# A change to a kernel

A Trainium2 kernel in raw Bass. Each change is traced through the code before it is run; then its result is given, and at the end why.

## The inputs

The reference program's inputs, by name, type and shape:

~~~text
x: float32 [64, 128, 256]
ctx_1024: float32 [64, 128, 256]
L0_xattn_W_q: float32 [256, 256]
L0_xattn_b_q: float32 [256]
L0_xattn_W_k: float32 [256, 256]
L0_xattn_b_k: float32 [256]
L0_xattn_W_v: float32 [256, 256]
L0_xattn_b_v: float32 [256]
L0_xattn_W_out: float32 [256, 256]
L0_xattn_b_out: float32 [256]
L0_ffn_W1: float32 [8, 256, 1024]
L0_ffn_b1: float32 [8, 1024]
L0_ffn_W2: float32 [8, 512, 256]
L0_ffn_b2: float32 [8, 256]
L0_ffn_Wr: float32 [256, 8]
L0_ffn_br: float32 [8]
~~~

## The kernel

This version passes the check below. Parts that the changes do not touch are left out, as marked.

~~~python
from contextlib import ExitStack
import concourse.bass as bass
from concourse import mybir
F32 = mybir.dt.float32
F32R = mybir.dt.float32r
BF16 = mybir.dt.bfloat16
I32 = mybir.dt.int32
U32 = mybir.dt.uint32
ALU = mybir.AluOpType
ACT = mybir.ActivationFunctionType
AX_X = mybir.AxisListType.X
P = 128
D = 256
KC = D // P
H = 16
DH = D // H
E = 8
TOPK = 2
F = 512
FC = F // P
EPS = 1e-5
SCALE = DH ** -0.5
GB = 4
LB = 8
HC = 4
NCH = H // HC
TERMS_Q = (0, 0, 1, 1, 0, 2)
TERMS_K = (0, 1, 0, 1, 2, 0)
SCG = 16 * GB * TOPK
NSTK = 2 * len(TERMS_Q)
KS = len(TERMS_Q) * DH
ROW = 272
TOK, GATE = D, D + 1
C_ID, C_TRI, C_ONE, C_I8, C_BASE, C_THR, C_BLK, C_T8, C_P, C_END = 0, 128, 256, 384, 392, 400, 464, 608, 672, 673
def sizes(NB):
    T = NB * P
    REG = T + P
    NBLK = (T * TOPK + E * (P - 1)) // P
    return T, REG, NBLK
def moe_layer(nc, x, ctx_in, wqT, wkT, wvT, woT, bq, bk, bv, bo, w1, b1, w2, b2, wr, br, cst, out):
    NB = x.shape[0]
    T, REG, NBLK = sizes(NB)
    NI = NB // LB
    assert NB % LB == 0 and NI >= 3
    xs = nc.dram_tensor("routed_rows", (E * REG + P, ROW), F32, kind="Internal").ap()
    assert NB // GB == E * KC
    w1p = [nc.dram_tensor(f"w1_{n}_dram", (E * D, 2 * F), F32, kind="Internal").ap() for n in ("hi", "lo")]
    outer = ExitStack()
    with outer:
        def sem(name):
            return outer.enter_context(nc.semaphore(name))
        bank = [outer.enter_context(nc.psum_tensor(f"bank{i}", [P, 512], F32)) for i in range(8)]
        consts = outer.enter_context(nc.sbuf_tensor("consts", [P, C_END], F32))
        cm = outer.enter_context(nc.sbuf_tensor("routed_before", [P, GB + 1, E], BF16))
        ones_bf = outer.enter_context(nc.sbuf_tensor("ones_bf", [P, P], BF16))
# ... lines 56 to 61 left out
def attention(nc, sem, bank, consts, ident, ones_bf, cm, s_const, s_carry, NB, NI, REG, xs,
              x, ctx_in, wqT, wkT, wvT, woT, bq, bk, bv, bo, wr, br, w1, w1p, cst, out):
    parts_dram = nc.dram_tensor("qk_parts_dram", (2, 3, KC, P, GB * P), BF16, kind="Internal").ap()
    def real(i, j):
        return not isinstance(i, int) or 0 <= LB * i + j < NB
    def count(i, j, per=1, done=None):
        return i * (LB * per) + (j * per + (per if done is None else done))
    def groups(i, j, per=1):
        return i * (LB // GB * per) + (j // GB + 1) * per
    def batch(i, j):
        return i * LB + j
    def group(i, j):
        return i * (LB // GB) + j // GB
    with ExitStack() as ctx:
        def sb(name, shape, dt):
            return ctx.enter_context(nc.sbuf_tensor(name, shape, dt))
# ... lines 78 to 103 left out
        qst = [sb(f"q_stack{i}", [P, H, GB * P], BF16) for i in range(2)]
        kst = [sb(f"k_stack{i}", [P, H, GB * P], BF16) for i in range(2)]
        va = sb("v_ones", [P, LB, H, 32], F32)
        mx = sb("row_max", [P, 2, H], F32)
# ... lines 108 to 127 left out
        mx8 = sb("top_vals", [P, GB, 8], F32)
        ix8 = sb("top_idx", [P, GB, 8], U32)
        ixf = sb("top_idx_f", [P, GB, TOPK], F32)
        oh = sb("onehot", [P, GB, TOPK, E], F32)
# ... lines 132 to 165 left out
        s_rk = sem("rank_done"); s_tp = sem("rank_read"); s_dsel = sem("dest_sel_done"); s_dstf = sem("dest_f_done")
        s_route = sem("routing_done"); s_zero = sem("v_zeroed"); s_ones = sem("ones_set"); s_sc = sem("rows_scattered"); s_free = sem("row_buffers_free")
        s_took = {"sp": sem("sp_waits_taken"), "dve": sem("dve_waits_taken"), "pool": sem("pool_waits_taken")}
        block = ctx.enter_context(nc.Block())
        def take(eng, name):
            eng.sem_inc(s_took[name], 1)
        def run(eng, slot, before):
            before()
            for j in range(LB):
                slot(0, j)
            with eng.Fori(1, NI - 1) as i:
                for j in range(LB):
                    slot(i, j)
            for j in range(LB):
                slot(NI - 1, j)
            for j in range(GB + 1):
                slot(NI, j)
        PROJ = {1: (("qk", 0), ("v", 0), ("qk", 1), ("v", 1)), 2: (("qk", 2), ("qk", 3), ("v", 2), ("v", 3))}
        def ahead(i, j, point, qk, v, xt):
            q, g1 = j % GB, (j // GB + 1) * GB
            if q in PROJ and real(i, g1):
                kind, n = PROJ[q][point]
                if kind == "qk":
                    qk(i, g1, n)
                else:
                    v(i, g1 + n)
            if q == 3 and point % 2 == 0 and real(i, g1 + GB):
                xt(i, g1 + GB + point // 2)
            if q == 0 and point % 2 == 0 and real(i, g1):
                xt(i, g1 + 2 + point // 2)
        def first_group(qk, v):
            for q in (1, 2):
                for kind, n in PROJ[q]:
                    if kind == "qk":
                        qk(0, 0, n)
                    else:
                        v(0, n)
        @block.sync
        def _(sp):
            def load_x(i, j):
                q = j % GB
                if real(i, j - GB):
                    sp.wait_ge(s_xn, groups(i, j - GB, 2) - (1 if q < 2 else 0))
                sp.dma_start(x_in[:, q, :], x[batch(i, j)]).then_inc(s_ldx[q], 16)
            def load_c(i, j):
                q = j % GB
                if real(i, j - GB):
                    sp.wait_ge(s_xT, count(i, j - GB))
                sp.dma_start(c_in[:, q, :], ctx_in[batch(i, j)]).then_inc(s_ldc[q], 16)
            def store_parts(i, j, o):
                w, c = o // KC, o % KC
                sp.wait_ge(s_p0, groups(i, j, 4) - 3 + o)
                sp.dma_start(parts_dram[w, 0, c], parts[:, o, 0, :]).then_inc(s_prt[w], 16)
                sp.wait_ge(s_p2, groups(i, j, 4) - 3 + o)
                sp.dma_start(parts_dram[w, 1:3, c].rearrange("t p n -> p t n"), parts[:, o, 1:3, :]).then_inc(s_prt[w], 16)
            def load_stack(i, j, w):
                par = (j // GB) % 2
                if real(i, j - 2 * GB):
                    sp.wait_ge(s_st, count(i, j - 2 * GB + GB - 1, NCH))
                    take(sp, "sp")
                stack, terms = ((qst, TERMS_Q), (kst, TERMS_K))[w]
                sp.wait_ge(s_prt[w], groups(i, j, 16 * 2 * KC))
                for s, part in enumerate(terms):
                    sp.dma_start(stack[par][DH * s:DH * (s + 1), :, :],
                                 parts_dram[w, part].rearrange("c (h d) n -> d (c h) n", d=DH)).then_inc(s_stk, 16)
# ... lines 231 to 249 left out
            def slot(i, j):
# ... lines 251 to 279 left out
                if real(i, j):
                    sp.wait_ge(s_mT, count(i, j))
                    for part in range(2):
                        sp.dma_start(qst[(j // GB) % 2][KS + part:KS + part + 1, :, q * P:(q + 1) * P],
                                     nmT[H * part:H * (part + 1), j % 2, :]).then_inc(s_mrow[j % 2], 16)
                if q == 1 and real(i, g1):
# ... lines 286 to 295 left out
        def _(pe):
            mm = nc.tensor.matmul
            def split3(dst, a_hi, a_lo, b_hi, b_lo):
                n = len(a_hi)
                for c in range(n):
                    mm(dst, a_hi[c], b_hi[c], start=(c == 0), stop=False)
                    mm(dst, a_hi[c], b_lo[c], start=False, stop=False)
                    last = mm(dst, a_lo[c], b_hi[c], start=False, stop=(c == n - 1))
                return last
# ... lines 305 to 318 left out
            def qk_proj(i, j, o):
                if o == 0:
                    pe.wait_ge(s_xl, count(i, j + GB - 1))
                elif o < 3:
                    pe.wait_ge(s_v, count(i, j + o - 1))
                else:
                    pe.wait_ge(s_ev, groups(i, j, 4) - 4 + o)
                w, c0, src = (0 if o < 2 else 1), (o % 2) * P, (0 if o < 2 else KC)
                split3(bank[5][:, :],
                       [w_hi[:, w, c, c0:c0 + P] for c in range(KC)], [w_lo[:, w, c, c0:c0 + P] for c in range(KC)],
                       [t_hi[:, src + c, :] for c in range(KC)], [t_lo[:, src + c, :] for c in range(KC)]
                       ).then_inc(s_qk, 1)
            def v_proj(i, j):
                q = j % GB
                if q < 3:
                    pe.wait_ge(s_ev, groups(i, j, 4) - (3, 2, 0)[q])
                else:
                    pe.wait_ge(s_v, count(i, j - 1))
                sl = slice(q * P, (q + 1) * P)
                split3(bank[5][:, 0:D],
                       [t_hi[:, KC + c, sl] for c in range(KC)], [t_lo[:, KC + c, sl] for c in range(KC)],
                       [w_hi[:, 2, c, :] for c in range(KC)], [w_lo[:, 2, c, :] for c in range(KC)]
                       ).then_inc(s_vm, 1)
            def scores(i, j, c):
                par, sl = (j // GB) % 2, slice((j % GB) * P, (j % GB + 1) * P)
                if c == 0 and j % GB == 0:
                    pe.wait_ge(s_stk, groups(i, j, 16 * NSTK))
                if c >= 2 or real(i, j - 1):
                    pe.wait_ge(s_mx, count(i, j, NCH, c - 1))
                for r in range(HC):
                    h = HC * c + r
                    last = mm(bank[c % 2][:, r * P:(r + 1) * P], qst[par][0:KS, h, sl], kst[par][0:KS, h, sl],
                              start=True, stop=True)
                last.then_inc(s_s, 1)
            def scores_T(i, j, c):
                par, sl = (j // GB) % 2, slice((j % GB) * P, (j % GB + 1) * P)
                if c == 0:
                    pe.wait_ge(s_mrow[j % 2], i * (LB // 2 * 32) + (j // 2 + 1) * 32)
                if c >= 2 or real(i, j - 1):
                    pe.wait_ge(s_exp, count(i, j, NCH, c - 1))
                for r in range(HC):
                    h = HC * c + r
                    last = mm(bank[2 + c % 2][:, r * P:(r + 1) * P], kst[par][0:KS + 2, h, sl],
                              qst[par][0:KS + 2, h, sl], start=True, stop=True)
                last.then_inc(s_st, 1)
            def pv(i, j, c):
                pe.wait_ge(s_exp, count(i, j, NCH, c + 1))
                if c == 0:
                    pe.wait_ge(s_v, count(i, j))
                    if real(i, j - 1):
                        pe.wait_ge(s_cu, count(i, j - 1))
                for r in range(HC):
                    last = mm(bank[4][32 * r:32 * r + 32, c * P:(c + 1) * P], va[:, j % LB, HC * c + r, :],
                              pT[:, c, r * P:(r + 1) * P], start=True, stop=True)
                last.then_inc(s_pv, 1)
            def bank6_read(i, j, *readers):
                for s, lag in readers:
                    if real(i, j - lag):
                        pe.wait_ge(s, count(i, j - lag))
                        break
            def before():
# ... lines 380 to 391 left out
                pe.wait_ge(s_bo, 1)
                pe.wait_ge(s_ones, 3)
            def slot(i, j):
                q = j % GB
# ... lines 396 to 466 left out
            def xT_hi(i, j):
                q = j % GB
                act.wait_ge(s_xT, count(i, j))
                if q == 0 and real(i, j - 1):
                    act.wait_ge(s_vm, count(i, j - 1))
                nc.scalar.activation(t_hi[:, :, q * P:(q + 1) * P],
                                     bank[5][:, :].rearrange("p (c n) -> p c n", c=4), ACT.Copy).then_inc(s_xh, 1)
            def qk_out(i, j, o):
                if o == 0 and real(i, j - GB):
                    act.wait_ge(s_p2, groups(i, j - GB, 4))
                act.wait_ge(s_qk, groups(i, j, 4) - 3 + o)
                nc.scalar.activation(rem[:, o, :], bank[5][:, :], ACT.Identity, bias=bqk[:, o:o + 1]).then_inc(s_ev, 1)
            def part1(i, j, o):
                act.wait_ge(s_r, groups(i, j, 4) - 3 + o)
                nc.scalar.activation(parts[:, o, 1, :], rem[:, o, :], ACT.Copy).then_inc(s_p1, 1)
            def v_rows(i, j):
                act.wait_ge(s_vm, count(i, j))
                if real(i, j - LB):
                    act.wait_ge(s_pv, count(i, j - LB, NCH))
                nc.scalar.activation(va[:, j % LB, :, 0:DH], bank[5][:, 0:D].rearrange("p (h d) -> p h d", h=H),
                                     ACT.Copy).then_inc(s_v, 1)
            def ln1_norm(i, j):
                act.wait_ge(s_rs1, groups(i, j, 2) - (1 if j % GB == 0 else 0))
                for h in range(2):
                    if real(i, j + h - GB):
                        act.wait_ge(s_xT, count(i, j + h - GB))
                    last = nc.scalar.activation(xn[:, j % GB + h, :], x_in[:, j % GB + h, :], ACT.Identity,
                                                bias=nb1[:, h:h + 1], scale=rs1[:, h:h + 1])
                last.then_inc(s_xn, 1)
            def exps(i, j, c):
                act.wait_ge(s_st, count(i, j, NCH, c + 1))
                if real(i, j - 1):
                    act.wait_ge(s_pv, count(i, j - 1, NCH, c + 1))
                nc.scalar.activation(pT[:, c, :], bank[2 + c % 2][:, :], ACT.Exp, scale=SCALE).then_inc(s_exp, 1)
# ... lines 501 to 525 left out
                    if real(i, jj - LB):
                        act.wait_ge(s_free, count(i, jj - LB) + LB)
                    nc.scalar.activation(xr[:, jj % LB, 0:D], x2[:, jj % 2, :], ACT.Identity,
                                         bias=nb2[:, jj % 2:jj % 2 + 1], scale=rs2[:, jj % 2:jj % 2 + 1]).then_inc(s_n2, 1)
                if q == 3 and real(i, j):
                    act.wait_ge(s_w1c, groups(i, j, 16))
                    nc.scalar.activation(w1ch.bitcast(F32R), w1c, ACT.Copy).then_inc(s_w1h, 1)
                if real(i, j - 2):
                    act.wait_ge(s_t2, count(i, j - 2))
                    if real(i, j - 3):
                        act.wait_ge(s_out, count(i, j - 3))
                    nc.scalar.activation(ch[:].rearrange("p c n -> p (c n)"), bank[7][:, 0:D], ACT.Copy).then_inc(s_ch, 1)
                ahead(i, j, 1, qk_out, v_rows, xT_hi)
                if q == 1 and real(i, g1):
                    part1(i, g1, 0)
                if q == 2 and real(i, g1):
                    part1(i, g1, 2)
                if real(i, j - 1):
                    exps(i, j - 1, 3)
                if real(i, j):
                    act.wait_ge(s_mt, count(i, j))
                    if real(i, j - 2):
                        act.wait_ge(s_mrow[j % 2], i * (LB // 2 * 32) + (j // 2) * 32)
                    nc.scalar.activation(nmT[:, j % 2, :], bank[6][0:2 * H, 0:P // 2].bitcast(BF16),
                                         ACT.Copy).then_inc(s_mT, 1)
                ahead(i, j, 2, qk_out, v_rows, xT_hi)
                if real(i, j - 3):
                    act.wait_ge(s_t3, count(i, j - 3))
                    if real(i, j - 4):
                        act.wait_ge(s_lg, count(i, j - 4))
                    nc.scalar.activation(nT[:].rearrange("p c n -> p (c n)"), bank[6][:, 0:D], ACT.Copy).then_inc(s_nT, 1)
                if real(i, j - 1):
                    act.wait_ge(s_pv, count(i, j - 1, NCH))
                    if real(i, j - 2):
                        act.wait_ge(s_t1, count(i, j - 2))
                    nc.scalar.activation(cu[:].rearrange("p c n -> p (c n)"), bank[4][:, :], ACT.Copy).then_inc(s_cu, 1)
                if q == 2 and real(i, g1):
                    part1(i, g1, 3)
                if q == 1 and real(i, g1):
                    part1(i, g1, 1)
                if q == 3 and real(i, j - 4):
                    act.wait_ge(s_gd, groups(i, j - 4))
                    nc.scalar.activation(ge[:], gd[:], ACT.Exp).then_inc(s_ge, 1)
                ahead(i, j, 3, qk_out, v_rows, xT_hi)
                if q in (1, 2) and real(i, g1 + GB):
                    ln1_norm(i, g1 + GB + 2 * (q - 1))
            run(act, slot, before)
        @block.vector
        def _(dve):
            V = nc.vector
            def ln1_stats(i, j):
                n = groups(i, j, 2) - (1 if j % GB == 0 else 0)
                for h in range(2):
                    dve.wait_ge(s_ldx[j % GB + h], groups(i, j, 16))
                    V.bn_stats(st1[:, h, :], x_in[:, j % GB + h, :]).then_inc(s_st1, 1)
                dve.wait_ge(s_st1, 2 * n)
                if real(i, j - 2):
                    dve.wait_ge(s_rs1, n - 1)
                take(dve, "dve")
                for h in range(2):
                    V.bn_aggr(mv1[:, h, :], st1[:, h, :]).then_inc(s_mv1, 1)
                dve.wait_ge(s_mv1, 2 * n)
                V.tensor_scalar(ve1[:], mv1[:, :, 1], EPS, None, ALU.add).then_inc(s_ve1, 1)
            def xT_lo(i, j):
                q = j % GB
                dve.wait_ge(s_xh, count(i, j))
                V.tensor_tensor(t_lo[:, :, q * P:(q + 1) * P], bank[5][:, :].rearrange("p (c n) -> p c n", c=4),
                                t_hi[:, :, q * P:(q + 1) * P].bitcast(F32), ALU.subtract).then_inc(s_xl, 1)
            def remainder(i, j, o):
                n = groups(i, j, 4) - 3 + o
                if o == 0 and real(i, j - GB):
                    dve.wait_ge(s_prt[1], groups(i, j - GB, 16 * 2 * KC))
                dve.wait_ge(s_ev, n)
                V.tensor_copy(parts[:, o, 0, :], rem[:, o, :]).then_inc(s_p0, 1)
                dve.wait_ge(s_p0, n)
                V.tensor_tensor(rem[:, o, :], rem[:, o, :], parts[:, o, 0, :], ALU.subtract).then_inc(s_r, 1)
            def maxima(i, j, c):
                dve.wait_ge(s_s, count(i, j, NCH, c + 1))
                V.tensor_reduce(mx[:, j % 2, HC * c:HC * (c + 1)], bank[c % 2][:, :].rearrange("p (h k) -> p h k", h=HC),
                                AX_X, ALU.max).then_inc(s_mx, 1)
            def top2(i, j):
                n, b0 = groups(i, j), j % LB
                dve.wait_ge(s_lgt, count(i, j + GB - 1))
                take(dve, "dve")
                for q in range(GB):
                    V.max(mx8[:, q, :], lg[:, b0 + q, :]).then_inc(s_top, 1)
                dve.wait_ge(s_top, n * GB)
                take(dve, "dve")
                for q in range(GB):
                    V.max_index(ix8[:, q, :], mx8[:, q, :], lg[:, b0 + q, :]).then_inc(s_ix, 1)
                V.tensor_tensor(gd[:], mx8[:, :, 1], mx8[:, :, 0], ALU.subtract).then_inc(s_gd, 1)
            def onehots(i, j):
                n = groups(i, j)
                dve.wait_ge(s_ix, n * GB)
                V.tensor_copy(ixf[:], ix8[:, :, 0:TOPK]).then_inc(s_ixf, 1)
                dve.wait_ge(s_ixf, n)
                for k in range(TOPK):
                    last = V.tensor_tensor(oh[:, :, k, :], ixf[:, :, k:k + 1].to_broadcast([P, GB, E]),
                                           consts[:, C_I8:C_I8 + E].rearrange("p (o e) -> p o e", o=1).to_broadcast([P, GB, E]),
                                           ALU.is_equal)
                last.then_inc(s_oh, 1)
                dve.wait_ge(s_oh, n)
                V.tensor_tensor(mask[:], oh[:, :, 0, :], oh[:, :, 1, :], ALU.add).then_inc(s_mask, 1)
            def carry(i, j, q):
                if q == 0:
                    dve.wait_ge(s_mask, groups(i, j))
                    V.tensor_copy(cm[:, 0, :], cm[:, GB, :]).then_inc(s_carry, 1)
                dve.wait_ge(s_carry, groups(i, j, GB + 1) - (GB - q))
                V.tensor_tensor(cm[:, q + 1, :], cm[:, q, :], mask[:, q, :], ALU.add).then_inc(s_carry, 1)
            def gates(i, j, step):
                n = groups(i, j)
                if step == 0:
                    dve.wait_ge(s_ge, n)
                    V.tensor_scalar(gden[:], ge[:], 1.0, None, ALU.add).then_inc(s_gden, 1)
                if step == 1:
                    dve.wait_ge(s_gden, n)
                    V.reciprocal(g12[:, :, 0], gden[:]).then_inc(s_g1, 1)
                if step == 2:
                    dve.wait_ge(s_g1, n)
                    V.tensor_tensor(g12[:, :, 1], g12[:, :, 0], ge[:], ALU.mult).then_inc(s_g2, 1)
                if step == 3:
                    dve.wait_ge(s_g2, n)
                    for k in range(TOPK):
                        V.tensor_tensor(gg[:, :, k, :], oh[:, :, k, :], g12[:, :, k:k + 1].to_broadcast([P, GB, E]),
                                        ALU.mult).then_inc(s_gg, 1)
            def ranks(i, j):
                dve.wait_ge(s_rk, groups(i, j))
                V.tensor_tensor(tpos[:], bank[7][:, 0:GB * E].rearrange("p (b e) -> p b e", b=GB),
                                consts[:, C_BASE:C_BASE + E].rearrange("p (o e) -> p o e", o=1).to_broadcast([P, GB, E]),
                                ALU.add).then_inc(s_tp, 1)
            def dests(i, j):
                n = groups(i, j)
                dve.wait_ge(s_tp, n)
                for k in range(TOPK):
                    V.tensor_tensor(dsel[:, :, k, :], oh[:, :, k, :], tpos[:], ALU.mult).then_inc(s_dsel, 1)
            def dest_sums(i, j):
                n = groups(i, j)
                dve.wait_ge(s_dsel, TOPK * n)
                V.tensor_reduce(dstf[:], dsel[:], AX_X, ALU.add).then_inc(s_dstf, 1)
            def row_ends(i, j):
                n = groups(i, j)
                b0, par = j % LB, (j // GB) % 2
                dve.wait_ge(s_dstf, n)
                if real(i, j - 2 * GB):
                    dve.wait_ge(s_free, count(i, j - 2 * GB + GB - 1) + LB)
                V.tensor_copy(dsti[:, par], dstf[:])
                dve.wait_ge(s_gg, TOPK * n)
                V.tensor_tensor(xr[:, b0:b0 + GB, GATE:GATE + E], gg[:, :, 0, :], gg[:, :, 1, :], ALU.add)
                V.tensor_copy(xr[:, b0:b0 + GB, TOK].bitcast(I32), tokf[:, b0:b0 + GB]).then_inc(s_route, 1)
                V.tensor_scalar(tokf[:, b0:b0 + GB], tokf[:, b0:b0 + GB], float(LB * P), None, ALU.add)
            def routing(i, j, point):
                q, g0 = j % GB, (j // GB) * GB
                if q == 3 and real(i, g0 - GB):
                    g = g0 - GB
                    if point == 1:
                        top2(i, g)
                    if point == 2:
                        onehots(i, g)
                    if point == 3:
                        carry(i, g, 0)
                        gates(i, g, 0)
                if q == 0 and real(i, j - 5):
                    g = g0 - 2 * GB
                    if point in ("max1", "cn", 0):
                        carry(i, g, {"max1": 1, "cn": 2, 0: 3}[point])
                    if point == "max3":
                        ranks(i, g)
                    if point == 1:
                        dests(i, g)
                        gates(i, g, 1)
                    if point == 2:
                        dest_sums(i, g)
                        gates(i, g, 2)
                    if point == 3:
                        gates(i, g, 3)
                        row_ends(i, g)
            def before():
                dve.sem_inc(s_free, LB)
                V.memset(mhalf[:], -0.5)
                V.memset(zero[:], 0.0)
                V.memset(cm[:, GB, :], 0.0)
                V.memset(ones_bf[:], 1.0)
                V.memset(xr[:, :, GATE + E:ROW], 0.0)
                dve.wait_ge(s_const, 16)
                V.tensor_copy(tri_bf[:], consts[:, C_TRI:C_TRI + P])
                V.tensor_copy(id_bf[:], ident)
                for b in range(LB):
                    last = V.tensor_scalar(tokf[:, b:b + 1], consts[:, C_P:C_P + 1], float(P * b), None, ALU.add)
                last.then_inc(s_set, 1)
                dve.wait_ge(s_w, 16 * 13)
                for c in range(KC):
                    last = V.tensor_copy(cn[:, c * P:(c + 1) * P], bvc[:, c:c + 1].to_broadcast([P, P]))
                last.then_inc(s_bvr, 1)
                dve.wait_ge(s_wh, 1)
                V.tensor_tensor(w_lo[:].rearrange("p a b c -> p (a b c)"), w_in[:].rearrange("p a b c -> p (a b c)"),
                                w_hi[:].rearrange("p a b c -> p (a b c)").bitcast(F32), ALU.subtract).then_inc(s_wl, 1)
                for h in range(2):
                    ln1_stats(0, 2 * h)
                for q in range(GB):
                    xT_lo(0, q)
                for k in range(2):
                    V.memset(kst[k][KS:KS + 2, :, :].rearrange("p h n -> p (h n)"), 1.0).then_inc(s_ones, 1)
                dve.wait_ge(s_bvo, 1)
                V.tensor_tensor(bob[:], bob[:], bank[7][:, 0:D], ALU.add).then_inc(s_bo, 1)
                for h in range(2, 4):
                    ln1_stats(0, 2 * h)
                first_group(remainder, lambda i, j: None)
                for q in range(2):
                    xT_lo(0, GB + q)
            def slot(i, j):
                q, g1 = j % GB, (j // GB + 1) * GB
                none = lambda i, j: None
                if real(i, j):
                    maxima(i, j, 0)
                jj = j - 3
                if real(i, jj):
                    dve.wait_ge(s_out, count(i, jj))
                    dve.wait_ge(s_xb, count(i, jj))
                    if real(i, jj - 2):
                        dve.wait_ge(s_n2, count(i, jj - 2))
                        dve.wait_ge(s_x2d[jj % 2], i * (LB // 2 * 16) + (jj - 2) // 2 * 16 + 16)
                    V.tensor_tensor(x2[:, jj % 2, :], bank[7][:, 0:D], xrb[:, jj % 2, :], ALU.add).then_inc(s_x2, 1)
                if real(i, j):
                    maxima(i, j, 1)
                if real(i, jj):
                    dve.wait_ge(s_x2, count(i, jj))
                    V.bn_stats(st2[:], x2[:, jj % 2, :]).then_inc(s_st2, 1)
                routing(i, j, "max1")
                psv = bank[6][:, :].rearrange("p (h d) -> p h d", h=H)
                if real(i, j - 2):
                    dve.wait_ge(s_t1, count(i, j - 2))
                    V.reciprocal(rs[:], psv[:, :, DH]).then_inc(s_rs, 1)
                if real(i, jj):
                    dve.wait_ge(s_st2, count(i, jj))
                    take(dve, "dve")
                    V.bn_aggr(mv2[:, jj % 2, :], st2[:]).then_inc(s_mv2, 1)
                if real(i, j - 2):
                    dve.wait_ge(s_rs, count(i, j - 2))
                    if real(i, j - 3):
                        dve.wait_ge(s_t2, count(i, j - 3))
                    V.tensor_tensor(cn[:].rearrange("p (h d) -> p h d", h=H), psv[:, :, 0:DH],
                                    rs[:].rearrange("p (h o) -> p h o", o=1).to_broadcast([P, H, DH]), ALU.mult).then_inc(s_cn, 1)
                if real(i, jj):
                    dve.wait_ge(s_mv2, count(i, jj))
                    if real(i, jj - 1):
                        dve.wait_ge(s_rs2, count(i, jj - 1))
                    V.tensor_scalar(ve2[:], mv2[:, jj % 2, 1:2], EPS, None, ALU.add).then_inc(s_ve2, 1)
                routing(i, j, "cn")
                if real(i, j):
                    maxima(i, j, 2)
                ahead(i, j, 0, remainder, none, xT_lo)
                routing(i, j, 0)
                if real(i, j):
                    maxima(i, j, 3)
                routing(i, j, "max3")
                if real(i, j):
                    dve.wait_ge(s_mx, count(i, j, NCH))
                    if real(i, j - 1):
                        dve.wait_ge(s_mt, count(i, j - 1))
                    V.tensor_scalar(nm[:, 0, :], mx[:, j % 2, :], -1.0, None, ALU.mult).then_inc(s_nmh, 1)
                    dve.wait_ge(s_nmh, count(i, j))
                    V.scalar_tensor_tensor(nm[:, 1, :], mx[:, j % 2, :], -1.0, nm[:, 0, :], ALU.mult,
                                           ALU.subtract).then_inc(s_nm, 1)
                if real(i, j - 2):
                    dve.wait_ge(s_ch, count(i, j - 2))
                    V.tensor_tensor(cl[:].rearrange("p c n -> p (c n)"), bank[7][:, 0:D],
                                    ch[:].rearrange("p c n -> p (c n)").bitcast(F32), ALU.subtract).then_inc(s_cl, 1)
                ahead(i, j, 1, remainder, none, xT_lo)
                routing(i, j, 1)
                ahead(i, j, 2, remainder, none, xT_lo)
                if real(i, j - 3):
                    dve.wait_ge(s_lg, count(i, j - 3))
                    V.tensor_tensor(lg[:, (j - 3) % LB, :], bank[6][:, 0:E], brb[:], ALU.add).then_inc(s_lgt, 1)
                if q == 3 and real(i, j):
                    dve.wait_ge(s_w1h, groups(i, j))
                    V.tensor_tensor(w1c.bitcast(F32R), w1c, w1ch, ALU.subtract).then_inc(s_w1l, 1)
                routing(i, j, 2)
                if q < 2 and real(i, g1 + GB):
                    ln1_stats(i, g1 + GB + 2 * q)
                ahead(i, j, 3, remainder, none, xT_lo)
                routing(i, j, 3)
            run(dve, slot, before)
        @block.gpsimd
        def _(pool):
            G = nc.gpsimd
            def part2(i, j, o):
                pool.wait_ge(s_p1, groups(i, j, 4) - 3 + o)
                G.tensor_tensor(parts[:, o, 2, :], rem[:, o, :], parts[:, o, 1, :], ALU.subtract).then_inc(s_p2, 1)
            def rstd(s_ve, s_pr, s_done, n, ve, mean, half, minus, rstd, shift):
                pool.wait_ge(s_ve, n)
                G.tensor_tensor(minus, zero[:, 0:half], mean, ALU.subtract).then_inc(s_pr, 1)
                G.tensor_tensor(rstd, ve, mhalf[:, 0:half], ALU.pow).then_inc(s_pr, 1)
                pool.wait_ge(s_pr, 2 * n)
                G.tensor_tensor(shift, minus, rstd, ALU.mult).then_inc(s_done, 1)
            def rstd1(i, j):
                n = groups(i, j, 2) - (1 if j % GB == 0 else 0)
                if real(i, j - 2):
                    pool.wait_ge(s_xn, n - 1)
                rstd(s_ve1, s_pr1, s_rs1, n, ve1[:], mv1[:, :, 0], 2, nm1[:], rs1[:], nb1[:])
            def free_rows(i, j):
                pool.wait_ge(s_sc, count(i, j, 16 * TOPK))
                pool.sem_inc(s_free, 1)
            def scatter(i, j):
                for k in range(TOPK):
                    G.indirect_dma_start(out=xs[:, :],
                                         out_offset=bass.IndirectOffsetOnAxis(
                                             ap=dsti[:, (j // GB) % 2, j % GB, k:k + 1], axis=0),
                                         in_=xr[:, j % LB, :], in_offset=None).then_inc(s_sc, 16)
            def before():
                G.memset(va[:].rearrange("p b h d -> p (b h d)"), 0.0).then_inc(s_zero, 1)
                pool.wait_ge(s_zero, 1)
                G.memset(va[:, :, :, DH:DH + 1], 1.0).then_inc(s_ones, 1)
                pool.wait_ge(s_set, 1)
                pool.wait_ge(s_w, 16 * 13)
                for h in range(4):
                    rstd1(0, 2 * h)
                for o in range(4):
                    part2(0, 0, o)
                pool.wait_ge(s_bo, 1)
            def slot(i, j):
                q, g1 = j % GB, (j // GB + 1) * GB
                if q in (1, 2) and real(i, g1 + GB):
                    rstd1(i, g1 + GB + 2 * (q - 1))
                if real(i, j - 2):
                    jj = j - 2
                    pool.wait_ge(s_ldr[jj % 2], i * (LB // 2 * 16) + (jj // 2 + 1) * 16)
                    if real(i, jj - 2):
                        pool.wait_ge(s_x2, count(i, jj - 2))
                    G.tensor_tensor(xrb[:, jj % 2, :], xres[:, jj % 2, :], bob[:], ALU.add).then_inc(s_xb, 1)
                if real(i, j - 3):
                    jj, k = j - 3, (j - 3) % 2
                    if real(i, jj - 2):
                        pool.wait_ge(s_n2, count(i, jj - 2))
                    rstd(s_ve2, s_pr2, s_rs2, count(i, jj), ve2[:], mv2[:, k, 0:1], 1, nm2[:, k:k + 1],
                         rs2[:, k:k + 1], nb2[:, k:k + 1])
                if j > 0 and real(i, j - 9):
                    free_rows(i, j - 9)
                if q == 1 and real(i, g1):
                    part2(i, g1, 0)
                if q == 2 and real(i, g1):
                    part2(i, g1, 2)
                    part2(i, g1, 3)
                if real(i, j - 8):
                    pool.wait_ge(s_route, groups(i, j - 8))
                    take(pool, "pool")
                    scatter(i, j - 8)
                    if j == LB - 1:
                        free_rows(i, j - 8)
                if q == 1 and real(i, g1):
                    part2(i, g1, 1)
                if isinstance(i, int) and i == NI and j == GB:
                    for b in range(1, GB):
                        scatter(i, j - 8 + b)
            run(pool, slot, before)
            pool.wait_ge(s_sc, 16 * TOPK * NB)
def experts(nc, sem, bank, consts, ident, ones_bf, cm, T, REG, NBLK, xs, w1p, b1, w2, b2, out):
    U = 4
    NT = (NBLK + U - 1) // U * U
    NTH = T // P
    NB1 = E * 2 * F
    with ExitStack() as ctx:
        def sb(name, shape, dt):
            return ctx.enter_context(nc.sbuf_tensor(name, shape, dt))
        w1h = sb("w1_hi", [P, E * KC * 2 * F], F32R)
        w1l = sb("w1_lo", [P, E * KC * 2 * F], F32R)
        w2s = sb("w2_sb", [P, E * FC * D], F32)
        bp = sb("bias_parts", [P, NB1 + E * D], BF16)
        scratch = sb("table_scratch", [P, (E + 2) * NT], F32)
        bsp = sb("bias_split", [P, NB1 // P + E * D // P], F32)
        bpt = sb("bias_part_tiles", [P, 3, NB1 // P + E * D // P], BF16)
        sel3 = sb("three_ones", [P, P], BF16)
        cnt = sb("counts", [P, E], F32)
        nbk = sb("blocks_of", [P, E], F32)
        incl = sb("blocks_upto", [P, E], F32)
        flat = scratch[0:1, :]
        ej, st = (flat[:, (E + k) * NT:(E + k + 1) * NT] for k in range(2))
        tab = sb("tables", [1, 2, NT], I32)
        prow = sb("idle_at", [1, E], I32)
        prf = sb("idle_at_f", [1, E], F32)
        xb = sb("block_rows", [P, 2, ROW], F32)
        tk = sb("block_tokens", [P, U], I32)
        gt = sb("block_gates", [P, U], F32)
        pad = xb[:, 1, :]
        xh = sb("block_T_hi", [P, 2, KC * P], F32R)
        xl = sb("block_T_lo", [P, 2, KC * P], F32R)
        sa = sb("silu_a", [P, F], F32)
        ac = sb("act", [P, F], F32)
        aT = sb("act_T", [P, FC, P], F32)
        yg = sb("y_gated", [P, 2, D], F32)
        s_cnt = sem("counts_summed"); s_t = sem("table_step"); s_tab = sem("tables_done")
        s_bl = sem("biases_loaded"); s_bs = sem("bias_step"); s_bd = sem("bias_parts_placed"); s_bz = sem("bias_zeroed")
        s_we = [sem(f"expert{e}_loaded") for e in range(E)]; s_ready = sem("experts_ready")
        s_pad = sem("idle_rows_ready"); s_pd = sem("idle_rows_stored")
        s_ld = [sem(f"block_loaded{k}") for k in range(2)]
        s_meta = sem("block_meta_read"); s_xT = sem("block_T_done"); s_xh = sem("block_hi_done"); s_xl = sem("block_lo_done")
        s_a = sem("w1a_done"); s_g = sem("w1g_done"); s_sa = sem("silu_done"); s_ac = sem("act_done")
        s_at = sem("act_T_done"); s_aT = sem("act_T_copied"); s_y = sem("w2_done"); s_yg = sem("y_gated_done")
        s_add = sem("rows_added"); s_turn = sem("add_turns")
        block = ctx.enter_context(nc.Block())
        def turns(eng, first, slot, last):
            first()
            for u in range(U):
                slot(0, u)
            with eng.Fori(1, NT // U - 1) as i:
                for u in range(U):
                    slot(i, u)
            for u in range(U):
                slot(NT // U - 1, u)
            last(NT // U)
        def blk(i, u):
            return i * U + u
        def real(i, u):
            return not isinstance(i, int) or 0 <= i * U + u < NT
        def n(i, u):
            return i * U + (u + 1)
        def idle_rows(eng, experts):
            for e in experts:
                r = eng.value_load(prow[0:1, e:e + 1], min_val=0, max_val=E * REG - P)
                eng.dma_start(xs[bass.ds(r, P), :], pad).then_inc(s_pd, 16)
        def n2(i, u):
            return i * (U // 2 * 16) + (u // 2 + 1) * 16
        @block.sync
        def _(sp):
            sp.dma_start(bsp[:, 0:NB1 // P], b1.rearrange("e n -> (e n)").rearrange("(p n) -> p n", p=P)).then_inc(s_bl, 16)
            sp.dma_start(bsp[:, NB1 // P:], b2.rearrange("e n -> (e n)").rearrange("(p n) -> p n", p=P)).then_inc(s_bl, 16)
            for e in range(E):
                pieces = []
                for c in range(KC):
                    at = (e * KC + c) * 2 * F
                    for dst, src in ((w1h, w1p[0]), (w1l, w1p[1])):
                        pieces.append((dst[:, at:at + 2 * F].bitcast(F32), src[e * D + c * P:e * D + (c + 1) * P, :]))
                pieces.append((w2s[:, e * FC * D:(e + 1) * FC * D].rearrange("p (c n) -> p c n", c=FC),
                               w2[e].rearrange("(c p) n -> p c n", p=P)))
                for k, (dst, src) in enumerate(pieces):
                    if e > 0:
                        sp.wait_ge(s_we[e if k else e - 1], 16 * (k if k else len(pieces)))
                    sp.dma_start(dst, src).then_inc(s_we[e], 16)
                    if e > 0 and k == 0:
                        sp.sem_inc(s_ready, 1)
                if e == 0:
                    sp.wait_ge(s_pad, 1)
                    idle_rows(sp, range(E // 2, E))
                    sp.dma_start(out[T:T + P, :], pad[:, 0:D]).then_inc(s_pd, 16)
                    sp.wait_ge(s_bs, 5)
                    sp.wait_ge(s_bz, 1)
                    for k in range(3):
                        sp.dma_start(bp[k:k + 1, 0:NB1].rearrange("o (p n) -> o p n", p=P),
                                     bpt[:, k, 0:NB1 // P]).then_inc(s_bd, 16)
                        sp.dma_start(bp[k:k + 1, NB1:].rearrange("o (p n) -> o p n", p=P),
                                     bpt[:, k, NB1 // P:]).then_inc(s_bd, 16)
                    sp.wait_ge(s_ld[1], 16)
            sp.wait_ge(s_we[E - 1], 16 * len(pieces))
            sp.sem_inc(s_ready, 1)
        @block.tensor
        def _(pe):
            mm = nc.tensor.matmul
            mm(bank[0][:, 0:E], ones_bf[:], cm[:, GB, :], start=True, stop=True).then_inc(s_cnt, 1)
            pe.wait_ge(s_bd, 16 * 6)
            def to_T(i, u):
                pe.wait_ge(s_ld[u % 2], n2(i, u))
                if real(i, u - 1):
                    pe.wait_ge(s_xl, n(i, u - 1))
                for c in range(KC):
                    last = nc.tensor.transpose(bank[4][:, c * P:(c + 1) * P], xb[:, u % 2, c * P:(c + 1) * P], ident)
                last.then_inc(s_xT, 1)
            def up(i, u, e, half):
                bk = bank[2 * (u % 2) + half]
                for c in range(KC):
                    h, l = (t[:, u % 2, c * P:(c + 1) * P] for t in (xh, xl))
                    at = e * (KC * 2 * F) + (c * 2 * F + half * F)
                    mm(bk[:, :], h, w1h[:, bass.ds(at, F)], start=(c == 0), stop=False)
                    mm(bk[:, :], h, w1l[:, bass.ds(at, F)], start=False, stop=False)
                    mm(bk[:, :], l, w1h[:, bass.ds(at, F)], start=False, stop=False)
                return mm(bk[:, :], sel3[:], bp[:, bass.ds(e * (2 * F) + half * F, F)], start=False, stop=True)
            def act_T(i, u):
                pe.wait_ge(s_ac, n(i, u))
                if real(i, u - 1):
                    pe.wait_ge(s_aT, n(i, u - 1))
                for c in range(FC):
                    last = nc.tensor.transpose(bank[5][:, c * P:(c + 1) * P], ac[:, c * P:(c + 1) * P], ident)
                last.then_inc(s_at, 1)
            def down(i, u, e):
                pe.wait_ge(s_aT, n(i, u))
                if real(i, u - 2):
                    pe.wait_ge(s_yg, n(i, u - 2))
                bk = bank[6 + u % 2]
                for c in range(FC):
                    mm(bk[:, 0:D], aT[:, c, :], w2s[:, bass.ds(e * (FC * D) + c * D, D)], start=(c == 0), stop=False)
                mm(bk[:, 0:D], sel3[:], bp[:, bass.ds(e * D + NB1, D)], start=False, stop=True).then_inc(s_y, 1)
            def expert(i, u):
                return pe.value_load(tab[0:1, 0, bass.ds(blk(i, u), 1)], min_val=0, max_val=E - 1)
            def slot(i, u):
                if real(i, u - 1):
                    act_T(i, u - 1)
                if real(i, u + 1):
                    to_T(i, u + 1)
                pe.wait_ge(s_xl, n(i, u))
                e = expert(i, u)
                pe.wait_ge(s_ready, e + 1)
                if real(i, u - 2):
                    pe.wait_ge(s_sa, n(i, u - 2))
                up(i, u, e, 0).then_inc(s_a, 1)
                if real(i, u - 2):
                    pe.wait_ge(s_ac, n(i, u - 2))
                up(i, u, e, 1).then_inc(s_g, 1)
                if real(i, u - 1):
                    down(i, u - 1, expert(i, u - 1))
            def last(i):
                act_T(i, -1)
                down(i, -1, expert(i, -1))
            turns(pe, lambda: to_T(0, 0), slot, last)
        @block.scalar
        def _(act):
            def load(i, u):
                r = act.value_load(tab[0:1, 1, bass.ds(blk(i, u), 1)], min_val=0, max_val=E * REG)
                if real(i, u - 2):
                    act.wait_ge(s_xT, n(i, u - 2))
                    act.wait_ge(s_meta, n(i, u - 2))
                act.dma_start(xb[:, u % 2, :], xs[bass.ds(r, P), :]).then_inc(s_ld[u % 2], 16)
            def first():
                act.wait_ge(s_pad, 1)
                idle_rows(act, range(E // 2))
                act.dma_start(xs[E * REG:E * REG + P, :], pad).then_inc(s_pd, 16)
                act.wait_ge(s_pd, 16 * (E + 2))
                load(0, 0)
                load(0, 1)
                x_hi(0, 0)
            def x_hi(i, u):
                act.wait_ge(s_xT, n(i, u))
                if real(i, u - 2):
                    act.wait_ge(s_g, n(i, u - 2))
                nc.scalar.activation(xh[:, u % 2, :], bank[4][:, 0:D], ACT.Copy).then_inc(s_xh, 1)
# ... lines 1058 to 1071 left out
            def last(i):
                act.wait_ge(s_at, n(i, -1))
                act.wait_ge(s_y, n(i, -2))
                nc.scalar.activation(aT[:].rearrange("p c n -> p (c n)"), bank[5][:, :], ACT.Copy).then_inc(s_aT, 1)
            turns(act, first, slot, last)
        @block.vector
        def _(dve):
            V = nc.vector
# ... lines 1080 to 1084 left out
            def step(ins):
                steps[0] += 1
                ins.then_inc(s_t, 1)
                dve.wait_ge(s_t, steps[0])
# ... lines 1089 to 1117 left out
            def bstep(ins):
                bsteps[0] += 1
                ins.then_inc(s_bs, 1)
                dve.wait_ge(s_bs, bsteps[0])
# ... lines 1122 to 1126 left out
            def x_lo(i, u):
                dve.wait_ge(s_xh, n(i, u))
                V.tensor_tensor(xl[:, u % 2, :], bank[4][:, 0:D], xh[:, u % 2, :].bitcast(F32), ALU.subtract).then_inc(s_xl, 1)
                if real(i, u - U):
                    dve.wait_ge(s_add, i * (U * 16) + (u - U + 1) * 16)
                V.tensor_copy(tk[:, u % U:u % U + 1], xb[:, u % 2, TOK:TOK + 1].bitcast(I32))
                e = dve.value_load(tab[0:1, 0, bass.ds(blk(i, u), 1)], min_val=0, max_val=E - 1)
                V.tensor_copy(gt[:, u % U:u % U + 1], xb[:, u % 2, bass.ds(e + GATE, 1)]).then_inc(s_meta, 1)
            def gate(i, u):
                dve.wait_ge(s_y, n(i, u))
                dve.wait_ge(s_meta, n(i, u))
                if real(i, u - 2):
                    dve.wait_ge(s_add, i * (U * 16) + (u - 2 + 1) * 16)
                V.tensor_scalar(yg[:, u % 2, :], bank[6 + u % 2][:, 0:D], gt[:, u % U:u % U + 1], None, ALU.mult).then_inc(s_yg, 1)
            def slot(i, u):
                if real(i, u + 1):
                    x_lo(i, u + 1)
                dve.wait_ge(s_g, n(i, u))
                dve.wait_ge(s_sa, n(i, u))
                if real(i, u - 1):
                    dve.wait_ge(s_at, n(i, u - 1))
                V.tensor_tensor(ac[:], bank[2 * (u % 2) + 1][:, :], sa[:], ALU.mult).then_inc(s_ac, 1)
                if real(i, u - 1):
                    gate(i, u - 1)
            turns(dve, lambda: x_lo(0, 0), slot, lambda i: gate(i, -1))
        @block.gpsimd
        def _(pool):
            nc.gpsimd.memset(bp[:].bitcast(U32), 0).then_inc(s_bz, 1)
            def slot(i, u):
                pool.wait_ge(s_yg, n(i, u))
                if real(i, u - 1):
                    pool.wait_ge(s_add, i * (U * 16) + u * 16)
                pool.sem_inc(s_turn, 1)
                nc.gpsimd.indirect_dma_start(out=out[:, :],
                                             out_offset=bass.IndirectOffsetOnAxis(ap=tk[:, u:u + 1], axis=0),
                                             in_=yg[:, u % 2, :], in_offset=None, compute_op=ALU.add).then_inc(s_add, 16)
            turns(pool, lambda: None, slot, lambda i: None)
            pool.wait_ge(s_add, 16 * NT)
_INS = ["x", "ctx_1024", "L0_xattn_W_q", "L0_xattn_W_k", "L0_xattn_W_v", "L0_xattn_W_out", "L0_xattn_b_q", "L0_xattn_b_k",
        "L0_xattn_b_v", "L0_xattn_b_out", "L0_ffn_W1", "L0_ffn_b1", "L0_ffn_W2", "L0_ffn_b2", "L0_ffn_Wr", "L0_ffn_br"]
_TRANSPOSED = ("L0_xattn_W_q", "L0_xattn_W_k", "L0_xattn_W_v", "L0_xattn_W_out")
def shape_constants(NB):
    import numpy as np
    T, REG, NBLK = sizes(NB)
# ... lines 1171 to 1183 left out
def kernel(**inputs):
# ... lines 1185 to 1189 left out
    NB = inputs["x"].shape[0]
    laid = {n: _np.ascontiguousarray(_np.asarray(inputs[n]).T if n in _TRANSPOSED else inputs[n]) for n in _INS}
    laid["constants"] = shape_constants(NB)
    for name, a in laid.items():
        arrays[f"in_{name}"] = a
        args.append(nc.dram_tensor(f"in_{name}", a.shape, mybir.dt.from_np(a.dtype), kind="ExternalInput").ap())
    args.append(nc.dram_tensor("out_rows", (NB * P + P, D), F32, kind="ExternalOutput").ap())
# ... lines 1197 to 1200 left out
~~~

## The check

Each version is built for the chip and then run in the instruction-level simulator with its race detector on. The run must end, and the outputs must be finite and agree with the reference within bounds. A version can fail by a data race, a semaphore race, a deadlock, NaN or inf, wrong values, a read of memory that it has not written, or a refusal by the build. The simulator fills memory that was never written with NaN and refuses most reads of bytes that still belong to an earlier tile.

## Change 1, to the kernel above

~~~diff
--- before.py
+++ after.py
@@ -723,8 +723,6 @@
                     ln1_stats(0, 2 * h)
                 for q in range(GB):
                     xT_lo(0, q)
-                for k in range(2):
-                    V.memset(kst[k][KS:KS + 2, :, :].rearrange("p h n -> p (h n)"), 1.0).then_inc(s_ones, 1)
                 dve.wait_ge(s_bvo, 1)
                 V.tensor_tensor(bob[:], bob[:], bank[7][:, 0:D], ALU.add).then_inc(s_bo, 1)
                 for h in range(2, 4):
@@ -835,6 +833,10 @@
                 G.memset(va[:].rearrange("p b h d -> p (b h d)"), 0.0).then_inc(s_zero, 1)
                 pool.wait_ge(s_zero, 1)
                 G.memset(va[:, :, :, DH:DH + 1], 1.0).then_inc(s_ones, 1)
+                for k in range(2):
+                    pool.wait_ge(s_ones, k + 1)
+                    G.memset(kst[k][KS:KS + 2, :, :].rearrange("p h n -> p (h n)").bitcast(U32), 0x3F803F80).then_inc(s_ones, 1)
+                pool.wait_ge(s_ones, 3)
                 pool.wait_ge(s_set, 1)
                 pool.wait_ge(s_w, 16 * 13)
                 for h in range(4):
~~~

### Trace

1. The hunks.
 - Hunk 1 (vector `before`) removes two bf16 memsets of 1.0 on `kst[0]` and `kst[1]`, rows `KS:KS+2`, each with one increment of `s_ones`. No wait goes with them.
 - Hunk 2 (gpsimd `before`) adds two memsets on the same rows, seen as U32 with value 0x3F803F80. It also adds waits on `s_ones` for 1 and 2, and a closing wait for 3.

2. Same bytes? `TERMS_Q` has 6 entries and DH is 16, so KS = 96 and the rows are partitions 96 and 97. One row of `kst[k]` is 16*512 = 8192 bf16, or 16384 bytes, contiguous after `rearrange("p h n -> p (h n)")`. Viewed as U32 that is 4096 words, a whole number, and the row length keeps each row start on a word. The kernel makes a two-byte to four-byte view elsewhere with `bp[:].bitcast(U32)`, also in a gpsimd memset. Every element of both rows is covered.

3. Same value? bf16 1.0 is 0x3F80, so a word holding two ones is 0x3F803F80. Would the constant be damaged if it passed through fp32? Its highest set bit is 29 and its lowest is 7, a span of 23 bits. A 24-bit significand holds that exactly, so a raw pattern and an fp32 immediate converted to uint32 give the same word. The Trainium skill does not say how memset encodes its immediate, but both encodings agree here.

4. Legal operand? The target is SBUF, start partition 96, two partitions. The Trainium skill's GPSIMD page lists memset among that engine's operations and bars it only from PSUM. Partitions 96 and 97 belong to one Q7 core. The start address needs only element alignment, 4 bytes for U32. The tensor's allocation address is not printed, but a 16384-byte row in an SBUF tensor gives no reason for a two-byte offset.

5. Count of `s_ones`. Before: one from Pool's `va[:, :, :, DH:DH + 1]` memset and two from the vector engine, total 3. After, all on Pool:
 - the `va` memset brings it to 1;
 - k=0: wait 1, memset `kst[0]`, value 2;
 - k=1: wait 2, memset `kst[1]`, value 3;
 - then wait 3.
 Could a wait be met by a different increment? At each wait only the preceding Pool memset can have supplied the last increment, since the next is issued only after the wait. PE's `pe.wait_ge(s_ones, 3)` still needs all three.

6. Can Pool block? Its first waits are `s_zero` at 1 and `s_ones` at 1, 2 and 3, all fed by its own earlier instructions. Then come `s_set` and `s_w`, as before. The new work depends on no other engine, so no cycle arises. It only delays `rstd1(0, 0)`, which the vector and scalar engines await by semaphore.

7. Races on rows 96 and 97 of `kst`.
 - `load_stack` writes `stack[par][DH * s:DH * (s + 1), :, :]` for s from 0 to 5, partitions 0 to 95, in the first and every later group.
 - The slot DMA to `KS + part` targets `qst`, a different tensor.
 - `scores` reads `kst[par][0:KS, ...]`, so it does not touch them.
 - `scores_T` reads `0:KS + 2`, only in slots, after PE's `before` has waited for `s_ones` 3.
 The first trip (group 0, par 0), a middle trip and the last all read constants written once.
 The allocations in the left-out lines could hold another view over `kst`; that is not visible and is not guessed at.

8. Order lost by the removal? Reaching `s_ones` 3 used to imply the vector engine had passed `xT_lo(0, 3)`. PE waits `pe.wait_ge(s_bo, 1)` on the line just above, and that increment comes from the vector add issued after those `xT_lo` calls. The vector queue is strict FIFO, and the data edge for `t_lo` is `s_xl`, waited in `qk_proj` at o == 0. Nothing rested on `s_ones` alone.

9. New neighbours on the vector engine. `xT_lo(0, 3)` writes `t_lo`; the next instruction adds `bob` and `bank[7]`, shares no written bytes with it, and waits for `s_bvo`. That add has one SBUF and one PSUM input, so it cannot be an instruction with two SBUF inputs in different quadrants.

10. New neighbours on Pool. The two `va` memsets stay ordered by `pool.wait_ge(s_zero, 1)`. The new memsets touch only `kst`, and `pool.wait_ge(s_ones, 3)` drains them before the rest. Could vector work in a two-port mode contend with them? By the skill's SBUF page that contention is an exclusive lock that delays one side, so it costs time only.

11. Weighing. No printed line yields a fault. The riskiest new access is the early Pool write to `kst` rows 96 and 97: the value matches both bf16 ones, and `pe.wait_ge(s_ones, 3)` orders it before `scores_T`. What remains open is an unseen alias of `kst` or a builder objection to the integer constant. The forecast is that the version passes.

Verdict before the run: it passes the check (chance of passing: 88 in 100).

### Result

The version passed the check.

## Why change 1 passed

A near version failed with a data race:

~~~text
RaceCondition: Serialization hazard (Pool instruction with Q7 core 6 writing SBUF partitions 96-111 then Pool instruction with Q7 core 0 writing SBUF partitions 96-111): the earlier instruction is Pool instruction #6 and engine Pool is only synchronized with Pool instructions through #5 when the current instruction issues; two Q7 cores both reading, or both writing, the same 16 SBUF partitions at the same time can corrupt data and hang the Pool engine (seen on trn2 hardware). Make the Pool engine wait for the earlier instruction's completion before it issues the current one.
Earlier instruction:
[cut]
~~~

From that version to this one:

~~~diff
--- before.py
+++ after.py
@@ -835,5 +835,7 @@
                 G.memset(va[:, :, :, DH:DH + 1], 1.0).then_inc(s_ones, 1)
                 for k in range(2):
+                    pool.wait_ge(s_ones, k + 1)
                     G.memset(kst[k][KS:KS + 2, :, :].rearrange("p h n -> p (h n)").bitcast(U32), 0x3F803F80).then_inc(s_ones, 1)
+                pool.wait_ge(s_ones, 3)
                 pool.wait_ge(s_set, 1)
                 pool.wait_ge(s_w, 16 * 13)
~~~

The risky place is the join between Pool memsets that start at different partitions. The settled rule for Pool compute instructions is that the Q7 cores are counted from the operand's start partition. The `va` memsets start at partition 0, so core 6 writes 96-111. The `kst` memsets start at KS = 96, so core 0 writes 96 and 97. The tensors differ, but two cores would write the same 16 partitions. The GPSIMD page adds that consecutive Pool instructions are no barrier between cores.

The near version lacked the waits on `s_ones`. Its message names core 6, then core 0, both writing 96-111, with Pool synchronized only through #5. Likely the pair is `G.memset(va[:, :, :, DH:DH + 1], 1.0)` and the first `kst` memset. In this version `pool.wait_ge(s_ones, k + 1)` at k=0 waits for 1, which only that `va` memset can supply. The closing `pool.wait_ge(s_ones, 3)` covers the reverse join, core 0 in `kst[1]` and then core 6 in the first full-height instruction of `rstd1`; a version lacking only that wait was not run. The wait for 2 stands between two memsets of the same start and the same core.

PE's `pe.wait_ge(s_ones, 3)` still orders both fills before `scores_T`, and 0x3F803F80 is two bf16 ones.

On a chip. No chip run of this version is shown, and a pass in the simulator leaves that open.

The trace in hindsight. The forecast was right. Step 5 carried the most weight: it showed that each wait on `s_ones` can be met only by the preceding Pool memset. Yet it used this only as a count. Step 10 looked at the Pool neighbours and never asked which cores write partitions 96-111 in two memsets with different starts, and step 11 ranked the value and the order before `scores_T` as the main risk, so the real hazard was not closed by reasoning. Step 7 left an unseen alias of `kst` open and step 4 the address alignment; the pass settles both for the simulator, along with the builder's acceptance of the integer constant.

To carry over. When a memset moves to Pool with a start partition different from its Pool neighbours, map the Q7 cores from each operand's start, and check for a completion wait at each join where different cores touch the same 16 partitions, even in different tensors.
